# A change to a kernel

A Trainium2 kernel in raw Bass. Each change is traced through the code before it is run; then its result is given, and at the end why.

## The inputs

From the reference program:

~~~python
kernel_name = 'mk_vit_tower_postln_d2_tok_img1024_r4_194d34'
~~~

The reference program's inputs, by name, type and shape:

~~~text
x: float32 [8, 256, 64, 2]
L0_tok_log_dt: float32 [256]
L0_tok_inv_A_real: float32 [256, 64]
L0_tok_A_imag: float32 [256, 64]
L0_tok_B_ri: float32 [256, 64, 2]
L0_attn_Wqkv: float32 [256, 768]
L0_attn_Wout: float32 [256, 256]
L0_attn_head_scales: float32 [8]
L0_attn_head_dirs: float32 [8, 3]
L0_ffn_ln_g: float32 [256]
L0_ffn_ln_b: float32 [256]
L0_ffn_wq: float32 [256, 256]
L0_ffn_wk: float32 [256, 256]
L0_ffn_wv: float32 [256, 256]
L0_ffn_wo: float32 [256, 256]
L0_ffn_gate_w: float32 [8, 256]
L0_ffn_w1: float32 [8, 256, 1024]
L0_ffn_b1: float32 [8, 1024]
L0_ffn_w2: float32 [8, 1024, 256]
L0_ffn_b2: float32 [8, 256]
L1_attn_Wq: float32 [256, 128]
L1_attn_Wk: float32 [256, 128]
L1_attn_Wv: float32 [256, 256]
L1_attn_Wgk1: float32 [256, 16]
L1_attn_Wgk2: float32 [16, 128]
L1_attn_bgk2: float32 [128]
L1_attn_Wg: float32 [256, 256]
L1_attn_Wo: float32 [256, 256]
L1_attn_gw: float32 [64]
L1_ffn_W1: float32 [8, 256, 1024]
L1_ffn_b1: float32 [8, 1024]
L1_ffn_W2: float32 [8, 1024, 256]
L1_ffn_b2: float32 [8, 256]
L1_ffn_Wg: float32 [256, 8]
L1_ffn_bg: float32 [8]
~~~

## The kernel

This version passes the check below. Parts that the changes do not touch are left out, as marked.

~~~python
import numpy as np
from contextlib import ExitStack
import concourse.bass as bass
from concourse import mybir
fp32 = mybir.dt.float32
f32r = mybir.dt.float32r
bf16 = mybir.dt.bfloat16
i32 = mybir.dt.int32
u32 = mybir.dt.uint32
ALU = mybir.AluOpType
ACT = mybir.ActivationFunctionType
AX = mybir.AxisListType
P = 128
B, T, D = 8, 256, 256
N_STATE = 64
DC = D // P
LN_EPS = 1e-5
NEG = -1e30
class Counted:
    def __init__(self, eng, sem):
        self.eng, self.sem, self.n = eng, sem, 0
    def mark(self, ins):
        self.n += 1
        ins.then_inc(self.sem, 1)
        return ins
    def step(self, ins):
        self.mark(ins)
        self.eng.wait_ge(self.sem, self.n)
    def sync(self):
        if self.n:
            self.eng.wait_ge(self.sem, self.n)
class Weights:
    def __init__(self, nc, ctx, whole, io):
        def sb(name, shape):
            return ctx.enter_context(nc.sbuf_tensor(name, shape, fp32))
        def rows_view(ap):
            return ap.rearrange("(c p) n -> p c n", p=P)
        self.loaded = whole.enter_context(nc.semaphore("weights_loaded"))
# ... lines 39 to 50 left out
        def w_in(dst, src):
            self.loads.append((dst, src))
# ... lines 53 to 57 left out
        for dst, n in ((self.wq1, "wq"), (self.wk1, "wk"), (self.wv1, "wv"), (self.wo1, "wo")):
# ... lines 59 to 70 left out
def s4_tokens(nc, ctx, whole, x, log_dt, inv_a_real, a_imag, b_ri, h0, ident, xs, weights):
    CH, HF, NB, NA = B, T // P, 64, 4
    HP, NG = P, 4
    GT = HP // NG
    M = CH * NA
    J = P // M
    TI = GT // J
    def sb(name, shape, dt=fp32):
        return ctx.enter_context(nc.sbuf_tensor(name, shape, dt))
# ... lines 80 to 99 left out
    ps = [ctx.enter_context(nc.psum_tensor(f"s4_ps{i}", [P, 512], fp32)) for i in range(8)]
    def sem(n):
        return whole.enter_context(nc.semaphore(n))
# ... lines 103 to 108 left out
    steps, psteps, constants = sem("s4_steps"), sem("s4_psteps"), sem("s4_constants")
    NLOAD = 4
    NT = 2 + 2 * CH
# ... lines 112 to 114 left out
    def cb_part(i):
        return cb[:, i].rearrange("p c f n -> p f c n")
# ... lines 117 to 119 left out
        for _ in n:
# ... lines 121 to 259 left out
            def negate(g):
                act.wait_ge(strides, g + 1)
                if g >= 2:
                    act.wait_ge(banks_full, g - 1)
                nc.scalar.mul(csn[g % 2][:, :, :, :], cs[g % 2][:, 1], -1.0).then_inc(negated, 1)
# ... lines 265 to 301 left out
class Signals:
    def __init__(self, nc, ctx, prefix):
        self.nc, self.ctx, self.prefix, self.all = nc, ctx, prefix, {}
    def __call__(self, name):
        if name not in self.all:
            self.all[name] = self.ctx.enter_context(self.nc.semaphore(f"{self.prefix}_{name}"))
        return self.all[name]
    def runs(self):
        numbers = sorted(x.num for x in self.all.values())
        starts = [n for n in numbers if n - 1 not in numbers]
        ends = [n + 1 for n in numbers if n + 1 not in numbers]
        return [range(a, b) for a, b in zip(starts, ends)]
def rsqrt_steps(s, v, x, y, a):
    s.step(v.tensor_scalar(y.bitcast(i32), x.bitcast(i32), 1, None, ALU.logical_shift_right))
    s.step(v.tensor_scalar(y.bitcast(i32), y.bitcast(i32), -1.0, float(0x5F3759DF), ALU.mult, ALU.add))
    for _ in range(3):
        s.step(v.scalar_tensor_tensor(a, y, -0.5, y, ALU.mult, ALU.mult))
        s.step(v.tensor_tensor(a, a, x, ALU.mult))
        s.step(v.scalar_tensor_tensor(y, a, 1.5, y, ALU.add, ALU.mult))
class Attention:
    RING = 4
    def __init__(self, name, heads, dim, causal):
        self.name, self.heads, self.dim, self.causal = name, heads, dim, causal
        self.rows = 4 * dim
        self.lanes = P // (2 * self.rows) or 1
        self.slots = 4
        self.group = self.lanes * self.slots
        self.per_batch = heads // self.group
        self.groups = 2 * self.per_batch
        self.vw = 32 if dim < 32 else 64
        self.quad = P // self.vw
        self.units = self.groups * self.group
    def lane_slot(self, n):
        return n // self.slots, n % self.slots
    def due(self, u, lag):
        end = u - lag
        return [end // self.quad] if 0 <= end < self.units and end % self.quad == self.quad - 1 else []
AV_LAG = 2
OUT_LAG = AV_LAG + 2
NORM_LAG = OUT_LAG + 1
PT_RING = 8
WARM = {"a0_stack": 40, "a1_stack": 40, "h2_t": 40, "g_qk": 35, "p2_t": 30}
def main_loop(nc, ctx, whole, io, h0, x3, ident, weights):
    NTB = 4
    TOK = NTB * P
    PAIRS = B // 2
    F = 1024
    FT = F // P
    E_IT = 2
    NHG, DK, DV = 4, 32, 64
    att0 = Attention("a0", 8, 32, True)
    att1 = Attention("a1", 32, 8, False)
    def sb(name, shape, dt=fp32, c=ctx):
        return c.enter_context(nc.sbuf_tensor(name, shape, dt))
    def dram(name, shape):
        return nc.dram_tensor(name, shape, fp32).ap()
    wt = weights
    gp, gq = sb("gp", [P, DC, 8, 3]), sb("gq", [P, DC, 8])
    identb = sb("identb", [P, P], bf16)
    mask_s, mask_t = sb("mask_s", [P, 3 * P], bf16), sb("mask_t", [P, 3 * P], bf16)
    mask_g = sb("mask_g", [P, P])
    ones2 = sb("ones2", [2, P], f32r)
    onesr = sb("onesr", [P, T])
    ha, hb, yb, ob, vb = (sb(n, [P, NTB, D]) for n in ("ha", "hb", "yb", "ob", "vb"))
    tt = sb("tt", [P, DC, TOK])
# ... lines 367 to 371 left out
    kst = sb("kst", [P, 4, 4, T], f32r)
    vpad = {a.name: sb(f"vpad_{a.name}", [P, 2, 2, a.group, a.vw]) for a in (att0, att1)}
    mx = sb("mx", [P, 2, 2, 8])
    rc = sb("rc", [P, 8])
    rows_hl = sb("rows_hl", [8, 2, 2, T], f32r)
    acc = [sb(f"acc{i}", [P, T]) for i in range(2)]
    sd = sb("sd", [P, 2, D])
    shared = ExitStack()
    hl = {k: sb(k, [P, 2, TOK], f32r, shared) for k in ("q_hi", "q_lo", "k_hi", "k_lo")}
    qst = sb("qst", [P, 4, 4, T], f32r, shared)
    mrow = sb("mrow", [2, 3, 4, T], f32r, shared)
    pt = [sb(f"pt{i}", [P, 2 * T], fp32, shared) for i in range(PT_RING)]
    shared.close()
    sb("parts_kept", [P, 3, 2, TOK], f32r, shared)
# ... lines 386 to 393 left out
    dr = sb("dr", [P, 2])
    gb = sb("gb", [P, NTB, D])
    ps = [ctx.enter_context(nc.psum_tensor(f"ps{i}", [P, 512], fp32)) for i in range(8)]
    xs = {a.name: {k: dram(f"{a.name}_{k}_parts", (a.heads, 4, a.dim, TOK)) for k in "qk"} for a in (att0, att1)}
    sg = Signals(nc, ctx, "m")
    once = Signals(nc, whole, "w")
    done, go = once("done"), {k: once(f"go_{k}") for k in ("sp", "pe", "act", "pool")}
    constants, ready = once("constants"), once("ready")
    pair_io = once("pair_io")
    def pair_ready(j):
        return 64 * j + 32
    MAX_ROW = 96
    def q1_at(g, lane):
        return q1[:, 3 - g % 4, lane]
    block_ctx = ExitStack()
    block = block_ctx.enter_context(nc.Block())
    def rows_view(ap):
        return ap.rearrange("(c p) n -> p c n", p=P)
    @block.sync
    def _(sp):
        def attention_operands(a):
            hw = P // a.dim
            def parts_out(n):
                t, which = n // 2, "qk"[n % 2]
                order = ("hi", "lo", "hi", "lo") if which == "q" else ("hi", "lo", "lo", "hi")
                for part in range(4):
                    if part < 2:
                        sp.wait_ge(sg(f"{a.name}_{order[part]}"), n + 1)
                    sp.dma_start(xs[a.name][which][t * hw:(t + 1) * hw, part, :, :],
                                 hl[f"{which}_{order[part]}"][:, t, :].bitcast(fp32))\
                        .then_inc(sg(f"{a.name}_parts_out{t}"), 16)
            def stack(g):
                bb, g1 = g // a.per_batch, g % a.per_batch
                t = 2 * g1 // a.per_batch
                sp.wait_ge(sg(f"{a.name}_parts_out{t}"), 16 * 8)
                if g >= a.RING:
                    sp.wait_ge(sg(a.name + "_st_full"), (g - a.RING + 1) * a.group)
                if a.lanes > 1 and g < a.RING:
                    sp.wait_ge(sg("q1_zero"), 1 if g < a.RING - 1 else 2)
                for which, st in (("q", qst), ("k", kst)):
                    for lane in range(a.lanes):
                        h = g1 * a.group + lane * a.slots
                        src = xs[a.name][which][h:h + a.slots, :, :, bb * T:(bb + 1) * T]
                        dst = q1_at(g, lane) if which == "q" and a.lanes > 1 else st[:, g % a.RING]
                        sp.dma_start(dst[64 * lane:64 * lane + a.rows, :, :].bitcast(fp32),
                                     src.rearrange("h p d t -> (p d) h t"))\
                            .then_inc(sg(f"{a.name}_stack{g % a.RING}"), 16)
            def send_rows(gr):
                sp.wait_ge(sg(a.name + "_rows"), gr + 1)
                if a.lanes == 1 and gr >= 3:
                    sp.wait_ge(sg(a.name + "_st_full"), (gr - 2) * a.group)
                for lane in range(a.lanes):
                    for part in range(2):
                        row = MAX_ROW + part
                        dst = mrow[part:part + 1, gr % 3] if a.lanes == 1 else q1_at(gr, lane)[row:row + 1]
                        sp.dma_start(dst.bitcast(fp32), rows_hl[lane * a.slots:(lane + 1) * a.slots, gr % 2, part, :]
                                     .bitcast(fp32)).then_inc(sg(f"{a.name}_rows_in{gr % 2}"), 16)
            parts_out(0)
            parts_out(1)
            parts_out(2)
            parts_out(3)
            for g in range(a.RING):
                stack(g)
            for g in range(a.groups):
                send_rows(g)
                if g >= 2 and g + 2 < a.groups:
                    stack(g + 2)
        def load_pair(j):
            for bb in range(2):
                sp.dma_start(ha[:, 2 * bb:2 * bb + 2, :],
                             h0[:, j + PAIRS * bb, :].rearrange("(k p) d -> p k d", p=P))\
                    .then_inc(pair_io, 16)
        load_pair(0)
        with sp.Fori(0, PAIRS) as j:
# ... lines 468 to 471 left out
                             io["L0_ffn_b1"][E_IT * j + e].rearrange("(c p) -> c p", p=P)).then_inc(sg("w_in"), 16)
                sp.dma_start(b2b[:, e, :], io["L0_ffn_b2"][E_IT * j + e].partition_broadcast(P))\
                    .then_inc(sg("w_in"), 16)
            attention_operands(att0)
            attention_operands(att1)
            sp.wait_ge(sg("ha_free"), 1)
            load_pair((j + 1) % PAIRS)
# ... lines 479 to 484 left out
            sp.sem_clear(go["sp"])
        sp.wait_ge(pair_io, pair_ready(PAIRS))
    @block.gpsimd
    def _(pool):
        g = nc.gpsimd
        g.memset(onesr[:, :], 1.0).then_inc(constants, 1)
        g.tensor_copy(identb[:, :], ident[:, :]).then_inc(constants, 1)
        g.memset(mask_s[:, :], 0.0).then_inc(constants, 1)
        g.memset(mask_t[:, :], 0.0).then_inc(constants, 1)
# ... lines 494 to 507 left out
        for a in (att0, att1):
            for buf in range(2):
                for kt in range(2):
                    g.memset(vpad[a.name][:, buf, kt, :, a.dim:a.dim + 1], 1.0).then_inc(constants, 1)
        pool.wait_ge(constants, 21)
        def attention_feed(a):
            def pad_v(gr):
                bb, g1 = gr // a.per_batch, gr % a.per_batch
                if gr >= 2:
                    pool.wait_ge(sg(a.name + "_av_done"), (gr - 1) * a.group)
                for kt in range(2):
                    last = g.tensor_copy(
                        vpad[a.name][:, gr % 2, kt, :, 0:a.dim],
                        vb[:, 2 * bb + kt, g1 * a.group * a.dim:(g1 + 1) * a.group * a.dim]
                        .rearrange("p (h d) -> p h d", d=a.dim))
                last.then_inc(sg(a.name + "_padded"), 1)
            pool.wait_ge(sg(a.name + "_v"), 2)
            for gr in range(a.groups):
                pad_v(gr)
        with pool.Fori(0, PAIRS) as j:
            attention_feed(att0)
            pool.wait_ge(sg("a0_st_full"), att0.units)
            g.memset(kst[MAX_ROW:MAX_ROW + 2, :, :, :].bitcast(fp32), 1.0).then_inc(sg("ones_row"), 1)
            pool.wait_ge(sg("ones_row"), 1)
            g.memset(q1[:, 1:, :, :, :].bitcast(fp32), 0.0).then_inc(sg("q1_zero"), 1)
            pool.wait_ge(sg("a1_parts_out0"), 16 * 8)
# ... lines 534 to 542 left out
    def _(pe):
        mm = nc.tensor.matmul
        pe.wait_ge(ready, 1)
        def keep_warm(n, bank=5):
            for _ in range(n):
                mm(ps[bank][:, 0:3 * P], identb[:, :], mask_s[:, :], start=True, stop=True)
        def transposes(src, name, after=None):
            if after:
                keep_warm(WARM.get(name, 0))
                pe.wait_ge(*after)
            for c in range(DC):
                for tb in range(NTB):
                    last = nc.tensor.transpose(ps[c][:, tb * P:(tb + 1) * P], src[:, tb, c * P:(c + 1) * P],
                                               ident[:, :])
                last.then_inc(sg(name + "_full"), 1)
        def qkv(a, wq, wk, wv, name):
            pe.wait_ge(sg(name + "_ev"), 2)
            for n, (t, w) in enumerate(((0, wq), (0, wk), (1, wq), (1, wk))):
                for c in range(DC):
                    last = mm(ps[2 + n][:, :], w[:, c, t * P:(t + 1) * P], tt[:, c, :],
                              start=c == 0, stop=c == DC - 1)
                last.then_inc(sg(a.name + "_qk_full"), 1)
            for tb in range(NTB):
                for c in range(DC):
                    last = mm(ps[6 + tb // 2][:, (tb % 2) * D:(tb % 2 + 1) * D],
                              tt[:, c, tb * P:(tb + 1) * P], wv[:, c, :], start=c == 0, stop=c == DC - 1)
                if tb % 2:
                    last.then_inc(sg(a.name + "_v_full"), 1)
        def project(w, name, ob_ready):
            transposes(ob, name + "_t", ob_ready)
            pe.wait_ge(sg(name + "_t_ev"), 2)
            for tb in range(NTB):
                for c in range(DC):
                    last = mm(ps[2 + tb // 2][:, (tb % 2) * D:(tb % 2 + 1) * D],
                              tt[:, c, tb * P:(tb + 1) * P], w[:, c, :], start=c == 0, stop=c == DC - 1)
                if tb % 2:
                    last.then_inc(sg(name + "_full"), 1)
        def attention(a):
            n_ = a.name
            stack_dmas = 2 * a.lanes
            def scores(u):
                g, n = u // a.group, u % a.group
                lane, slot = a.lane_slot(n)
                if u >= 2:
                    pe.wait_ge(sg(n_ + "_max"), u - 1)
                q = qst[:, g % a.RING] if a.lanes == 1 else q1_at(g, lane)
                rows = a.rows if a.lanes == 1 else MAX_ROW
                for qb in range(2):
                    o = ps[u % 2][:, qb * T:(qb + 1) * T]
                    last = mm(o, q[0:rows, slot, qb * P:(qb + 1) * P], kst[0:rows, g % a.RING, slot, :],
                              start=True, stop=not a.causal)
                    if a.causal:
                        last = mm(o[:, qb * P:], identb[:, :], mask_s[:, P:3 * P - qb * P], start=False, stop=True)
                last.then_inc(sg(n_ + "_s_full"), 1)
            def scores_t(u):
                g, n = u // a.group, u % a.group
                lane, slot = a.lane_slot(n)
                if u >= 2:
                    pe.wait_ge(sg(n_ + "_exp"), u - 1)
                q = qst[:, g % a.RING] if a.lanes == 1 else q1_at(g, lane)
                rows = a.rows if a.lanes == 1 else MAX_ROW + 2
                for kt in range(2):
                    o = ps[2 + u % 2][:, kt * T:(kt + 1) * T]
                    last = mm(o, kst[0:rows, g % a.RING, slot, kt * P:(kt + 1) * P], q[0:rows, slot, :],
                              start=True, stop=a.lanes > 1)
                    if a.lanes == 1:
                        mm(o, ones2[:, :], mrow[:, g % 3, slot, :], start=False, stop=False)
                        last = mm(o[:, 0:(kt + 1) * P], identb[:, :], mask_t[:, P - kt * P:2 * P], start=False,
                                  stop=True)
                last.then_inc(sg(n_ + "_st_full"), 1)
            def values(k):
                if k >= 2:
                    pe.wait_ge(sg(n_ + "_acc"), k - 1)
                pe.wait_ge(sg(n_ + "_exp"), (k + 1) * a.quad)
                for kt in range(2):
                    q0 = P if a.causal and kt else 0
                    for i in range(a.quad):
                        u = k * a.quad + i
                        g, n = u // a.group, u % a.group
                        last = mm(ps[4 + k % 2][i * a.vw:(i + 1) * a.vw, q0:T], vpad[a.name][:, g % 2, kt, n, :],
                                  pt[u % PT_RING][:, kt * T + q0:(kt + 1) * T], start=kt == 0, stop=kt == 1)
                last.then_inc(sg(n_ + "_av_done"), a.quad)
            def outputs_t(k):
                pe.wait_ge(sg(n_ + "_acc"), k + 1)
                if k:
                    pe.wait_ge(sg(n_ + "_norm"), k)
                for qb in range(2):
                    last = nc.tensor.transpose(ps[7][:, qb * P:(qb + 1) * P],
                                               acc[k % 2][:, qb * P:(qb + 1) * P], ident[:, :])
                last.then_inc(sg(n_ + "_o_full"), 1)
            def maxima_t(g):
                pe.wait_ge(sg(n_ + "_max"), (g + 1) * a.group)
                if g:
                    pe.wait_ge(sg(n_ + "_rows"), g)
                for qb in range(2):
                    last = nc.tensor.transpose(ps[6][0:a.group, qb * P:(qb + 1) * P],
                                               mx[:, g % 2, qb, 0:a.group], ident[:, :])
                last.then_inc(sg(n_ + "_mt_full"), 1)
            def after_scores(u):
                for k in a.due(u, OUT_LAG):
                    outputs_t(k)
                for k in a.due(u, AV_LAG):
                    values(k)
            pe.wait_ge(constants, 21)
            pe.wait_ge(sg(n_ + "_v"), 2)
            if a.lanes > 1:
                pe.wait_ge(sg("ones_row"), 1)
            pe.wait_ge(sg(n_ + "_hi"), 4)
            pe.wait_ge(sg(n_ + "_lo"), 4)
            keep_warm(WARM[n_ + "_stack"])
            for p in range(a.groups + 2):
                gs, gt = p, p - 2
                if gs < a.groups:
                    pe.wait_ge(sg(f"{n_}_stack{gs % a.RING}"), 16 * stack_dmas * (gs // a.RING + 1))
                if gt >= 0:
                    pe.wait_ge(sg(f"{n_}_rows_in{gt % 2}"), 16 * 2 * a.lanes * (gt // 2 + 1))
                    pe.wait_ge(sg(n_ + "_padded"), gt + 1)
                for n in range(a.group):
                    if gt >= 0:
# ... lines 662 to 741 left out
        with pe.Fori(0, PAIRS) as j:
            transposes(ha, "h_t", (pair_io, pair_ready(j)))
            qkv(att0, wt.wqkv0[:, :, 0:D], wt.wqkv0[:, :, D:2 * D], wt.wqkv0[:, :, 2 * D:], "h_t")
            attention(att0)
            project(wt.wout0, "p0", (sg("a0_norm"), att0.units // att0.quad))
            transposes(ob, "xn_t", (sg("xn"), 1))
            qkv(att1, wt.wq1, wt.wk1, wt.wv1, "xn_t")
# ... lines 749 to 758 left out
    def _(act):
        sc = nc.scalar
        act.wait_ge(ready, 1)
        def transposed(name):
            act.wait_ge(sg(name + "_full"), 1)
            sc.copy(tt[:, 0, :], ps[0][:, :]).then_inc(sg(name + "_ev"), 1)
        def qkv(a):
            for n in range(4):
                act.wait_ge(sg(a.name + "_qk_full"), n + 1)
                sc.copy(hl[("q_hi", "k_hi")[n % 2]][:, n // 2, :], ps[2 + n][:, :]).then_inc(sg(a.name + "_hi"), 1)
            for n in range(2):
                act.wait_ge(sg(a.name + "_v_full"), n + 1)
                sc.copy(vb[:, 2 * n:2 * n + 2, :], ps[6 + n][:, :].rearrange("p (b d) -> p b d", b=2))\
                    .then_inc(sg(a.name + "_v"), 1)
        def attention(a):
            n_ = a.name
            def heads_out(k):
                act.wait_ge(sg(n_ + "_av_done"), (k + 1) * a.quad)
                if k >= 2:
                    act.wait_ge(sg(n_ + "_o_full"), k - 1)
                sc.copy(acc[k % 2][:, :], ps[4 + k % 2][:, 0:T]).then_inc(sg(n_ + "_acc"), 1)
            for u in range(a.units):
                act.wait_ge(sg(n_ + "_st_full"), u + 1)
                if u >= PT_RING:
                    act.wait_ge(sg(n_ + "_av_done"), u - PT_RING + 1)
                sc.activation(pt[u % PT_RING][:, :], ps[2 + u % 2][:, :], ACT.Exp).then_inc(sg(n_ + "_exp"), 1)
                for k in a.due(u, AV_LAG):
                    heads_out(k)
            for u in range(a.units, a.units + AV_LAG):
                for k in a.due(u, AV_LAG):
                    heads_out(k)
        def experts():
            act.wait_ge(sg("b1_full"), 1)
            sc.copy(b1c[:, :], ps[6][:, 0:E_IT * FT]).then_inc(sg("b1_ev"), 1)
            act.wait_ge(sg("b1_ev"), 1)
            for n in range(E_IT * FT // 2):
                act.wait_ge(sg("up_full"), n + 1)
                for i in range(2):
                    f = 2 * n + i
                    sc.activation(hid[:, f // FT, f % FT, :], ps[2 + n % 4][:, i * T:(i + 1) * T], ACT.Gelu,
                                  bias=b1c[:, f:f + 1]).then_inc(sg("up_ev"), 1)
        def linear_attention():
# ... lines 801 to 808 left out
            act.wait_ge(sg("g_z"), 1)
            sc.activation(ge[:, :], ge[:, :], ACT.Exp).then_inc(sg("g_a"), 1)
            act.wait_ge(sg("g_a"), 1)
            sc.activation(ge[:, :], ge[:, :], ACT.Ln, bias=1.0).then_inc(sg("g_a"), 1)
            act.wait_ge(sg("g_d"), 1)
            sc.activation(ge[:, :], gz[:, :], ACT.Exp).then_inc(sg("g_a"), 1)
            sc.activation(gm[:, :], gz[:, :], ACT.Exp, scale=-1.0).then_inc(sg("g_a"), 1)
            act.wait_ge(sg("g_vg"), 8)
            sc.activation(yb[:, :, :], gb[:, :, :], ACT.Exp, scale=-1.0).then_inc(sg("g_a"), 1)
            sc.activation(dr[:, :], dr[:, :], ACT.Exp).then_inc(sg("g_dr"), 1)
            act.wait_ge(sg("g_kt_full"), 1)
            sc.copy(kT[:, :, :], ps[6][:, 0:2 * P].rearrange("p (b k) -> p b k", b=2)).then_inc(sg("g_kt"), 1)
            for tb in range(NTB):
                act.wait_ge(sg("g_o_full"), tb + 1)
                sc.activation(hb[:, tb, :], ps[(0, 1, 6, 7)[tb]][:, 0:D], ACT.Square).then_inc(sg("g_sq"), 1)
        with act.Fori(0, PAIRS) as j:
            transposed("h_t")
            qkv(att0)
            attention(att0)
            transposed("p0_t")
            transposed("xn_t")
# ... lines 830 to 840 left out
    def _(dve):
# ... lines 842 to 852 left out
            s.step(v.tensor_scalar(wt.wqkv0[:, c, 0:D], wt.wqkv0[:, c, 0:D], att0.dim ** -0.5, None, ALU.mult))
            s.step(v.tensor_tensor(wq[:, c, :, 0:3], wq[:, c, :, 0:3], gp[:, c], ALU.add))
        s.step(v.tensor_scalar(wt.wq1[:, :, :], wt.wq1[:, :, :], att1.dim ** -0.5, None, ALU.mult))
        s.step(v.tensor_copy(ones2[:, :], onesr[0:2, 0:P]))
        v.tensor_copy(rc[:, 0:1], onesr[:, 0:1]).then_inc(ready, 1)
        s = None
        def transposed(name):
            dve.wait_ge(sg(name + "_full"), 2)
            v.tensor_copy(tt[:, 1, :], ps[1][:, :]).then_inc(sg(name + "_ev"), 1)
        def qkv(a):
            for n in range(4):
                dve.wait_ge(sg(a.name + "_hi"), n + 1)
                w = ("q", "k")[n % 2]
                v.tensor_tensor(hl[w + "_lo"][:, n // 2, :], ps[2 + n][:, :], hl[w + "_hi"][:, n // 2, :]
                                .bitcast(fp32), ALU.subtract).then_inc(sg(a.name + "_lo"), 1)
        def attention(a, s):
            n_ = a.name
            def maximum(u):
                g, n = u // a.group, u % a.group
                dve.wait_ge(sg(n_ + "_s_full"), u + 1)
                if n == 0 and g >= 2:
                    dve.wait_ge(sg(n_ + "_mt_full"), g - 1)
                v.tensor_reduce(mx[:, g % 2, :, n], ps[u % 2][:, :].rearrange("p (b k) -> p b k", b=2),
                                AX.X, ALU.max, negate=True).then_inc(sg(n_ + "_max"), 1)
            def rows(g):
                dve.wait_ge(sg(n_ + "_mt_full"), g + 1)
                if g >= 2:
                    dve.wait_ge(sg(f"{n_}_rows_in{g % 2}"), 16 * 2 * a.lanes * (g // 2))
                hi, lo = (rows_hl[0:a.group, g % 2, i, :] for i in range(2))
                s.step(v.tensor_copy(hi, ps[6][0:a.group, 0:T]))
                v.tensor_tensor(lo, ps[6][0:a.group, 0:T], hi.bitcast(fp32), ALU.subtract)\
                    .then_inc(sg(n_ + "_rows"), 1)
            def normalise(k):
                dve.wait_ge(sg(n_ + "_o_full"), k + 1)
                h = k * a.quad % a.heads
                bb = k * a.quad // a.heads
                o = ps[7][:, 0:2 * P].rearrange("p (b h w) -> p b h w", b=2, h=a.quad)
                s.step(v.reciprocal(rc[:, 0:2 * a.quad].rearrange("p (b h) -> p b h", b=2), o[:, :, :, a.dim]))
                v.tensor_tensor(ob[:, 2 * bb:2 * bb + 2, h * a.dim:(h + a.quad) * a.dim]
                                .rearrange("p b (h d) -> p b h d", h=a.quad), o[:, :, :, 0:a.dim],
                                rc[:, 0:2 * a.quad].rearrange("p (b h) -> p b h", b=2).unsqueeze(3)
                                .to_broadcast([P, 2, a.quad, a.dim]), ALU.mult).then_inc(sg(n_ + "_norm"), 1)
            for p in range(a.groups + 2):
                gs, gt = p, p - 2
                for n in range(a.group):
                    if gs < a.groups:
                        maximum(gs * a.group + n)
                    for k in a.due(gt * a.group + n, NORM_LAG):
                        normalise(k)
                if gs < a.groups:
                    rows(gs)
            for u in range(a.units, a.units + NORM_LAG):
                for k in a.due(u, NORM_LAG):
                    normalise(k)
        def normalised(s, src, dst, root):
            for tb in range(NTB):
                s.mark(v.tensor_scalar(dst[:, tb, :], src[:, tb, :], mv[:, tb, 0:1], root[:, tb:tb + 1],
                                       ALU.subtract, ALU.mult))
        def layernorm(s, src, dst):
            s.sync()
            for tb in range(NTB):
                s.mark(v.bn_aggr(mv[:, tb, :], stats[:, tb, :]))
            s.sync()
            x_, y_, a_ = (r[:, 0:NTB] for r in rs)
            s.step(v.tensor_scalar(x_, mv[:, :, 1], LN_EPS, None, ALU.add))
            rsqrt_steps(s, v, x_, y_, a_)
            if dst is not None:
                normalised(s, src, dst, rs[1])
                s.sync()
        def statistics(s, src, blocks):
            for tb in blocks:
                s.mark(v.bn_stats(stats[:, tb, :], src[:, tb, :]))
        def add_projection(s, name, resid, dst, normed):
            for n in range(2):
                dve.wait_ge(sg(name + "_full"), n + 1)
                s.step(v.tensor_tensor(dst[:, 2 * n:2 * n + 2, :],
                                       ps[2 + n][:, :].rearrange("p (b d) -> p b d", b=2),
                                       resid[:, 2 * n:2 * n + 2, :], ALU.add))
                if normed:
                    statistics(s, dst, (2 * n, 2 * n + 1))
        def signal(s, name):
            s.sync()
            dve.sem_inc(sg(name), 1)
        def experts(s):
            dve.wait_ge(sg("w_in"), 16 * 4 * E_IT)
            for e in range(E_IT):
                for bb in range(2):
                    s.mark(v.tensor_tensor(hb[:, 2 * bb + e, :], hb[:, 2 * bb + e, :], b2b[:, e, :], ALU.add))
            s.sync()
            for e in range(E_IT):
                for bb in range(2):
                    dve.wait_ge(sg("down_full"), 2 * e + bb + 1)
                    s.step(v.tensor_tensor(yb[:, 2 * bb + e, :], ps[(0, 1, 6, 7)[2 * e + bb]][:, 0:D],
                                           hb[:, 2 * bb + e, :], ALU.add))
                    statistics(s, yb, (2 * bb + e,))
# ... lines 948 to 972 left out
            v.tensor_tensor(ks[:, :], ps[3][:, :], gm[:, :], ALU.mult).then_inc(sg("g_qk"), 1)
# ... lines 974 to 1009 left out
        with dve.Fori(0, PAIRS) as j:
            s = Counted(dve, sg("dve_steps"))
            transposed("h_t")
            qkv(att0)
            attention(att0, s)
            transposed("p0_t")
            add_projection(s, "p0", ha, yb, True)
# ... lines 1017 to 1056 left out
def expert_mixture(nc, ctx, io, x3, xs, ys, out, ident):
    NTB = B * T // P
    E, F = 8, 1024
    FT = F // P
    GRP, NG = 4, NTB // 4
    TILES = xs.shape[0] // P
    HALF = F // 2
    KH = FT // 2
    XR = 4
    GR = 8
    def sb(name, shape, dt=fp32):
        return ctx.enter_context(nc.sbuf_tensor(name, shape, dt))
    sg = Signals(nc, ctx, "x")
    acc = sb("x_acc", [P, NTB, D])
# ... lines 1071 to 1081 left out
    before, ones = sb("x_before", [P, P]), sb("x_ones", [P, P])
# ... lines 1083 to 1089 left out
    slotf, slot = sb("x_slotf", [P, 2, NTB]), sb("x_slot", [P, 2, NTB], u32)
    stats, mv = sb("x_stats", [P, NTB, 6]), sb("x_mv", [P, NTB, 2])
    rs = [sb(f"x_rs{i}", [P, GRP]) for i in range(3)]
    ps = [ctx.enter_context(nc.psum_tensor(f"x_ps{i}", [P, 512], fp32)) for i in range(8)]
# ... lines 1094 to 1107 left out
            def load_tile(i):
                if i >= XR:
                    sp.wait_ge(sg("xt_full"), i - XR + 1)
                sp.dma_start(xt[:, i % XR, :], xs[i * P:(i + 1) * P, :]).then_inc(sg(f"xt_in{i % XR}"), 16)
# ... lines 1112 to 1153 left out
            def group_t(g):
                pe.wait_ge(sg(f"x_in{g}"), 16)
                if g >= 2:
                    for c in range(DC):
                        pe.wait_ge(sg(f"xT{c}"), g - 1)
                for c in range(DC):
                    for k in range(GRP):
                        last = tr(ps[g % 2 * 2 + c][:, k * P:(k + 1) * P], acc[:, g * GRP + k, c * P:(c + 1) * P],
                                  ident[:, :])
                    last.then_inc(sg("xT_full"), 1)
            def scores(g):
                for c in range(DC):
                    pe.wait_ge(sg(f"xT{c}"), g + 1)
                for k in range(GRP):
                    tb = g * GRP + k
                    for c in range(DC):
                        last = mm(ps[4][:, tb * E:(tb + 1) * E], xTr[:, g % 2, c, k * P:(k + 1) * P], wg[:, c, :],
                                  start=c == 0, stop=c == DC - 1)
                last.then_inc(sg("scores_full"), 1)
# ... lines 1173 to 1184 left out
            def rows_t(i):
                pe.wait_ge(sg(f"xt_in{i % XR}"), 16 * (i // XR + 1))
                if i >= 2:
                    pe.wait_ge(sg("xtT"), i - 1)
                for c in range(DC):
                    last = tr(ps[6 + i % 2][:, c * P:(c + 1) * P], xt[:, i % XR, c * P:(c + 1) * P], ident[:, :])
                last.then_inc(sg("xt_full"), 1)
# ... lines 1192 to 1239 left out
            def rows_in(i):
                act.wait_ge(sg("xt_full"), i + 1)
                if i >= 2:
                    act.wait_ge(sg("up_full"), 2 * (i - 1))
                sc.copy(xtT[:, i % 2, :, :], ps[6 + i % 2][:, 0:D].rearrange("p (c t) -> p c t", c=DC))\
                    .then_inc(sg("xtT"), 1)
# ... lines 1246 to 1264 left out
            def over(ap):
                return ap.unsqueeze(2).to_broadcast(shape)
# ... lines 1267 to 1373 left out
def two_layers(nc, io, out):
    h0 = nc.dram_tensor("h0", (T, B, D), fp32).ap()
    x3 = nc.dram_tensor("x3", (B, T, D), fp32).ap()
    TOP, E = 2, 8
    slots = ((TOP * B * T + E * (P - 1)) // P) * P
    xs = nc.dram_tensor("x_slots", (slots, D), fp32).ap()
    ys = nc.dram_tensor("y_slots", (slots, D), fp32).ap()
    with ExitStack() as whole:
        ident = whole.enter_context(nc.sbuf_tensor("ident", [P, P], fp32))
# ... lines 1383 to 1391 left out
_UNUSED = ("L0_ffn_gate_w",)
def kernel(**inputs):
# ... lines 1394 to 1397 left out
    for name, value in inputs.items():
# ... lines 1399 to 1404 left out
        io[name] = nc.dram_tensor(f"in_{name}", a.shape, mybir.dt.from_np(a.dtype), kind="ExternalInput").ap()
    out = nc.dram_tensor("out_h", (B, T, D), fp32, kind="ExternalOutput").ap()
# ... lines 1407 to 1409 left out
~~~

## The check

Each version is built for the chip and then run in the instruction-level simulator with its race detector on. The run must end, and the outputs must be finite and agree with the reference within bounds. A version can fail by a data race, a semaphore race, a deadlock, NaN or inf, wrong values, a read of memory that it has not written, or a refusal by the build. The simulator fills memory that was never written with NaN and refuses most reads of bytes that still belong to an earlier tile.

## Change 1, to the kernel above

~~~diff
--- before.py
+++ after.py
@@ -340,7 +340,7 @@
 OUT_LAG = AV_LAG + 2
 NORM_LAG = OUT_LAG + 1
 PT_RING = 8
-WARM = {"a0_stack": 40, "a1_stack": 40, "h2_t": 40, "g_qk": 35, "p2_t": 30}
+WARM = {"a1_stack": 40, "h2_t": 40, "g_qk": 35, "p2_t": 30}
 def main_loop(nc, ctx, whole, io, h0, x3, ident, weights):
     NTB = 4
     TOK = NTB * P
@@ -360,7 +360,7 @@
     identb = sb("identb", [P, P], bf16)
     mask_s, mask_t = sb("mask_s", [P, 3 * P], bf16), sb("mask_t", [P, 3 * P], bf16)
     mask_g = sb("mask_g", [P, P])
-    ones2 = sb("ones2", [2, P], f32r)
+    ones_r = sb("ones_r", [P, P], f32r)
     onesr = sb("onesr", [P, T])
     ha, hb, yb, ob, vb = (sb(n, [P, NTB, D]) for n in ("ha", "hb", "yb", "ob", "vb"))
     tt = sb("tt", [P, DC, TOK])
@@ -378,8 +378,10 @@
     sd = sb("sd", [P, 2, D])
     shared = ExitStack()
     hl = {k: sb(k, [P, 2, TOK], f32r, shared) for k in ("q_hi", "q_lo", "k_hi", "k_lo")}
-    qst = sb("qst", [P, 4, 4, T], f32r, shared)
-    mrow = sb("mrow", [2, 3, 4, T], f32r, shared)
+    qk0 = sb("qk0", [P, 2, DC, TOK], fp32, shared)
+    mrow = sb("mrow", [P, 3, T], f32r, shared)
+    mx3 = sb("mx3", [P, 2, 4, 3], fp32, shared)
+    sb("below_pt", [P, 17 * T], fp32, shared)
     pt = [sb(f"pt{i}", [P, 2 * T], fp32, shared) for i in range(PT_RING)]
     shared.close()
     sb("parts_kept", [P, 3, 2, TOK], f32r, shared)
@@ -394,7 +396,7 @@
     dr = sb("dr", [P, 2])
     gb = sb("gb", [P, NTB, D])
     ps = [ctx.enter_context(nc.psum_tensor(f"ps{i}", [P, 512], fp32)) for i in range(8)]
-    xs = {a.name: {k: dram(f"{a.name}_{k}_parts", (a.heads, 4, a.dim, TOK)) for k in "qk"} for a in (att0, att1)}
+    xs = {a.name: {k: dram(f"{a.name}_{k}_parts", (a.heads, 4, a.dim, TOK)) for k in "qk"} for a in (att1,)}
     sg = Signals(nc, ctx, "m")
     once = Signals(nc, whole, "w")
     done, go = once("done"), {k: once(f"go_{k}") for k in ("sp", "pe", "act", "pool")}
@@ -428,24 +430,22 @@
                 sp.wait_ge(sg(f"{a.name}_parts_out{t}"), 16 * 8)
                 if g >= a.RING:
                     sp.wait_ge(sg(a.name + "_st_full"), (g - a.RING + 1) * a.group)
-                if a.lanes > 1 and g < a.RING:
+                if g < a.RING:
                     sp.wait_ge(sg("q1_zero"), 1 if g < a.RING - 1 else 2)
-                for which, st in (("q", qst), ("k", kst)):
+                for which in "qk":
                     for lane in range(a.lanes):
                         h = g1 * a.group + lane * a.slots
                         src = xs[a.name][which][h:h + a.slots, :, :, bb * T:(bb + 1) * T]
-                        dst = q1_at(g, lane) if which == "q" and a.lanes > 1 else st[:, g % a.RING]
+                        dst = q1_at(g, lane) if which == "q" else kst[:, g % a.RING]
                         sp.dma_start(dst[64 * lane:64 * lane + a.rows, :, :].bitcast(fp32),
                                      src.rearrange("h p d t -> (p d) h t"))\
                             .then_inc(sg(f"{a.name}_stack{g % a.RING}"), 16)
             def send_rows(gr):
                 sp.wait_ge(sg(a.name + "_rows"), gr + 1)
-                if a.lanes == 1 and gr >= 3:
-                    sp.wait_ge(sg(a.name + "_st_full"), (gr - 2) * a.group)
                 for lane in range(a.lanes):
                     for part in range(2):
                         row = MAX_ROW + part
-                        dst = mrow[part:part + 1, gr % 3] if a.lanes == 1 else q1_at(gr, lane)[row:row + 1]
+                        dst = q1_at(gr, lane)[row:row + 1]
                         sp.dma_start(dst.bitcast(fp32), rows_hl[lane * a.slots:(lane + 1) * a.slots, gr % 2, part, :]
                                      .bitcast(fp32)).then_inc(sg(f"{a.name}_rows_in{gr % 2}"), 16)
             parts_out(0)
@@ -458,6 +458,13 @@
                 send_rows(g)
                 if g >= 2 and g + 2 < a.groups:
                     stack(g + 2)
+        def causal_rows(gr):
+            sp.wait_ge(sg("a0_rows"), gr + 1)
+            if gr >= 3:
+                sp.wait_ge(sg("a0_st_full"), (gr - 2) * att0.group)
+            for part in range(2):
+                sp.dma_start(mrow[part::32, gr % 3, :].bitcast(fp32),
+                             rows_hl[0:4, gr % 2, part, :].bitcast(fp32)).then_inc(sg(f"a0_rows_in{gr % 2}"), 16)
         def load_pair(j):
             for bb in range(2):
                 sp.dma_start(ha[:, 2 * bb:2 * bb + 2, :],
@@ -472,7 +479,8 @@
                              io["L0_ffn_b1"][E_IT * j + e].rearrange("(c p) -> c p", p=P)).then_inc(sg("w_in"), 16)
                 sp.dma_start(b2b[:, e, :], io["L0_ffn_b2"][E_IT * j + e].partition_broadcast(P))\
                     .then_inc(sg("w_in"), 16)
-            attention_operands(att0)
+            for gr in range(att0.groups):
+                causal_rows(gr)
             attention_operands(att1)
             sp.wait_ge(sg("ha_free"), 1)
             load_pair((j + 1) % PAIRS)
@@ -577,6 +585,96 @@
                               tt[:, c, tb * P:(tb + 1) * P], w[:, c, :], start=c == 0, stop=c == DC - 1)
                 if tb % 2:
                     last.then_inc(sg(name + "_full"), 1)
+        def causal_attention():
+            a = att0
+            def scores(u0):
+                g, t, bb = u0 // 4, u0 // 4 % 2, u0 // 8
+                c = bb * T
+                for u in (u0, u0 + 1):
+                    if u >= 2:
+                        pe.wait_ge(sg("a0_max"), u - 1)
+                for qb in range(2):
+                    for u in (u0, u0 + 1):
+                        r = slice(32 * (u % 4), 32 * (u % 4) + 32)
+                        mm(ps[u % 2][:, 0:P] if qb == 0 else ps[u % 2][:, P:3 * P],
+                           qk0[r, 0, t, c + qb * P:c + (qb + 1) * P], qk0[r, 1, t, c:c + (qb + 1) * P],
+                           start=qb == 0, stop=False, skip_group_check=True)
+                for u in (u0, u0 + 1):
+                    mm(ps[u % 2][:, :].rearrange("p (b k) -> p b k", b=2)[:, :, 0:P], identb[:, :],
+                       mask_s[:, P:2 * P].unsqueeze(1).to_broadcast([P, 2, P]), start=False, stop=True,
+                       skip_group_check=True).then_inc(sg("a0_s_full"), 1)
+            def scores_t(u0):
+                g, t, bb = u0 // 4, u0 // 4 % 2, u0 // 8
+                c = bb * T
+                for u in (u0, u0 + 1):
+                    if u >= 2:
+                        pe.wait_ge(sg("a0_exp"), u - 1)
+                for kt in range(2):
+                    cols = slice(0, T) if kt == 0 else slice(T, 3 * P)
+                    for u in (u0, u0 + 1):
+                        r = slice(32 * (u % 4), 32 * (u % 4) + 32)
+                        mm(ps[2 + u % 2][:, cols], qk0[r, 1, t, c + kt * P:c + (kt + 1) * P],
+                           qk0[r, 0, t, c + kt * P:c + T], start=kt == 0, stop=False, skip_group_check=True)
+                    for u in (u0, u0 + 1):
+                        r = slice(32 * (u % 4), 32 * (u % 4) + 2)
+                        mm(ps[2 + u % 2][:, cols], ones_r[r, :], mrow[r, g % 3, kt * P:T], start=False, stop=False,
+                           skip_group_check=True)
+                for u in (u0, u0 + 1):
+                    mm(ps[2 + u % 2][:, :].rearrange("p (b k) -> p b k", b=2)[:, :, 0:P], identb[:, :],
+                       mask_t[:, P:2 * P].unsqueeze(1).to_broadcast([P, 2, P]), start=False, stop=True,
+                       skip_group_check=True).then_inc(sg("a0_st_full"), 1)
+            def values(k):
+                if k >= 2:
+                    pe.wait_ge(sg("a0_acc"), k - 1)
+                pe.wait_ge(sg("a0_exp"), 2 * (k + 1))
+                for kt in range(2):
+                    for i in range(2):
+                        u = 2 * k + i
+                        last = mm(ps[4 + k % 2][i * 64:(i + 1) * 64, kt * P:T], vpad["a0"][:, u // 4 % 2, kt, u % 4, :],
+                                  pt[u % PT_RING][:, 0:T] if kt == 0 else pt[u % PT_RING][:, T:3 * P],
+                                  start=kt == 0, stop=kt == 1)
+                last.then_inc(sg("a0_av_done"), 2)
+            def outputs_t(k):
+                pe.wait_ge(sg("a0_acc"), k + 1)
+                if k:
+                    pe.wait_ge(sg("a0_norm"), k)
+                for qb in range(2):
+                    last = nc.tensor.transpose(ps[7][:, qb * P:(qb + 1) * P],
+                                               acc[k % 2][:, qb * P:(qb + 1) * P], ident[:, :])
+                last.then_inc(sg("a0_o_full"), 1)
+            def maxima_t(g):
+                pe.wait_ge(sg("a0_both"), g + 1)
+                if g:
+                    pe.wait_ge(sg("a0_rows"), g)
+                for qb in range(2):
+                    last = nc.tensor.transpose(ps[6][0:4, qb * P:(qb + 1) * P], mx3[:, g % 2, :, qb], ident[:, :])
+                last.then_inc(sg("a0_mt_full"), 1)
+            def after_scores(u):
+                for k in a.due(u, OUT_LAG):
+                    outputs_t(k)
+                for k in a.due(u, AV_LAG):
+                    values(k)
+            pe.wait_ge(constants, 21)
+            pe.wait_ge(sg("a0_v"), 2)
+            pe.wait_ge(sg("a0_q"), 2)
+            pe.wait_ge(sg("a0_k"), 2)
+            for p in range(a.groups + 2):
+                gs, gt = p, p - 2
+                if gt >= 0:
+                    pe.wait_ge(sg(f"a0_rows_in{gt % 2}"), 16 * 2 * (gt // 2 + 1))
+                    pe.wait_ge(sg("a0_padded"), gt + 1)
+                for n in (0, 2):
+                    if gt >= 0:
+                        scores_t(gt * 4 + n)
+                    if gs < a.groups:
+                        scores(gs * 4 + n)
+                    if gt >= 0:
+                        after_scores(gt * 4 + n)
+                        after_scores(gt * 4 + n + 1)
+                if gs < a.groups:
+                    maxima_t(gs)
+            for u in range(a.units, a.units + OUT_LAG):
+                after_scores(u)
         def attention(a):
             n_ = a.name
             stack_dmas = 2 * a.lanes
@@ -585,42 +683,33 @@
                 lane, slot = a.lane_slot(n)
                 if u >= 2:
                     pe.wait_ge(sg(n_ + "_max"), u - 1)
-                q = qst[:, g % a.RING] if a.lanes == 1 else q1_at(g, lane)
-                rows = a.rows if a.lanes == 1 else MAX_ROW
+                q = q1_at(g, lane)
                 for qb in range(2):
                     o = ps[u % 2][:, qb * T:(qb + 1) * T]
-                    last = mm(o, q[0:rows, slot, qb * P:(qb + 1) * P], kst[0:rows, g % a.RING, slot, :],
-                              start=True, stop=not a.causal)
-                    if a.causal:
-                        last = mm(o[:, qb * P:], identb[:, :], mask_s[:, P:3 * P - qb * P], start=False, stop=True)
+                    last = mm(o, q[0:MAX_ROW, slot, qb * P:(qb + 1) * P], kst[0:MAX_ROW, g % a.RING, slot, :],
+                              start=True, stop=True)
                 last.then_inc(sg(n_ + "_s_full"), 1)
             def scores_t(u):
                 g, n = u // a.group, u % a.group
                 lane, slot = a.lane_slot(n)
                 if u >= 2:
                     pe.wait_ge(sg(n_ + "_exp"), u - 1)
-                q = qst[:, g % a.RING] if a.lanes == 1 else q1_at(g, lane)
-                rows = a.rows if a.lanes == 1 else MAX_ROW + 2
+                q, rows = q1_at(g, lane), MAX_ROW + 2
                 for kt in range(2):
                     o = ps[2 + u % 2][:, kt * T:(kt + 1) * T]
                     last = mm(o, kst[0:rows, g % a.RING, slot, kt * P:(kt + 1) * P], q[0:rows, slot, :],
-                              start=True, stop=a.lanes > 1)
-                    if a.lanes == 1:
-                        mm(o, ones2[:, :], mrow[:, g % 3, slot, :], start=False, stop=False)
-                        last = mm(o[:, 0:(kt + 1) * P], identb[:, :], mask_t[:, P - kt * P:2 * P], start=False,
-                                  stop=True)
+                              start=True, stop=True)
                 last.then_inc(sg(n_ + "_st_full"), 1)
             def values(k):
                 if k >= 2:
                     pe.wait_ge(sg(n_ + "_acc"), k - 1)
                 pe.wait_ge(sg(n_ + "_exp"), (k + 1) * a.quad)
                 for kt in range(2):
-                    q0 = P if a.causal and kt else 0
                     for i in range(a.quad):
                         u = k * a.quad + i
                         g, n = u // a.group, u % a.group
-                        last = mm(ps[4 + k % 2][i * a.vw:(i + 1) * a.vw, q0:T], vpad[a.name][:, g % 2, kt, n, :],
-                                  pt[u % PT_RING][:, kt * T + q0:(kt + 1) * T], start=kt == 0, stop=kt == 1)
+                        last = mm(ps[4 + k % 2][i * a.vw:(i + 1) * a.vw, 0:T], vpad[a.name][:, g % 2, kt, n, :],
+                                  pt[u % PT_RING][:, kt * T:(kt + 1) * T], start=kt == 0, stop=kt == 1)
                 last.then_inc(sg(n_ + "_av_done"), a.quad)
             def outputs_t(k):
                 pe.wait_ge(sg(n_ + "_acc"), k + 1)
@@ -645,8 +734,7 @@
                     values(k)
             pe.wait_ge(constants, 21)
             pe.wait_ge(sg(n_ + "_v"), 2)
-            if a.lanes > 1:
-                pe.wait_ge(sg("ones_row"), 1)
+            pe.wait_ge(sg("ones_row"), 1)
             pe.wait_ge(sg(n_ + "_hi"), 4)
             pe.wait_ge(sg(n_ + "_lo"), 4)
             keep_warm(WARM[n_ + "_stack"])
@@ -742,7 +830,7 @@
         with pe.Fori(0, PAIRS) as j:
             transposes(ha, "h_t", (pair_io, pair_ready(j)))
             qkv(att0, wt.wqkv0[:, :, 0:D], wt.wqkv0[:, :, D:2 * D], wt.wqkv0[:, :, 2 * D:], "h_t")
-            attention(att0)
+            causal_attention()
             project(wt.wout0, "p0", (sg("a0_norm"), att0.units // att0.quad))
             transposes(ob, "xn_t", (sg("xn"), 1))
             qkv(att1, wt.wq1, wt.wk1, wt.wv1, "xn_t")
@@ -770,8 +858,17 @@
                 act.wait_ge(sg(a.name + "_v_full"), n + 1)
                 sc.copy(vb[:, 2 * n:2 * n + 2, :], ps[6 + n][:, :].rearrange("p (b d) -> p b d", b=2))\
                     .then_inc(sg(a.name + "_v"), 1)
+        def causal_qkv():
+            for t in range(2):
+                act.wait_ge(sg("a0_qk_full"), 2 * t + 1)
+                sc.copy(qk0[:, 0, t, :], ps[2 + 2 * t][:, :]).then_inc(sg("a0_q"), 1)
+            for n in range(2):
+                act.wait_ge(sg("a0_v_full"), n + 1)
+                sc.copy(vb[:, 2 * n:2 * n + 2, :], ps[6 + n][:, :].rearrange("p (b d) -> p b d", b=2))\
+                    .then_inc(sg("a0_v"), 1)
         def attention(a):
             n_ = a.name
+            wide = 3 * P if a.causal else 2 * T
             def heads_out(k):
                 act.wait_ge(sg(n_ + "_av_done"), (k + 1) * a.quad)
                 if k >= 2:
@@ -781,7 +878,7 @@
                 act.wait_ge(sg(n_ + "_st_full"), u + 1)
                 if u >= PT_RING:
                     act.wait_ge(sg(n_ + "_av_done"), u - PT_RING + 1)
-                sc.activation(pt[u % PT_RING][:, :], ps[2 + u % 2][:, :], ACT.Exp).then_inc(sg(n_ + "_exp"), 1)
+                sc.activation(pt[u % PT_RING][:, 0:wide], ps[2 + u % 2][:, 0:wide], ACT.Exp).then_inc(sg(n_ + "_exp"), 1)
                 for k in a.due(u, AV_LAG):
                     heads_out(k)
             for u in range(a.units, a.units + AV_LAG):
@@ -823,7 +920,7 @@
                 sc.activation(hb[:, tb, :], ps[(0, 1, 6, 7)[tb]][:, 0:D], ACT.Square).then_inc(sg("g_sq"), 1)
         with act.Fori(0, PAIRS) as j:
             transposed("h_t")
-            qkv(att0)
+            causal_qkv()
             attention(att0)
             transposed("p0_t")
             transposed("xn_t")
@@ -853,7 +950,7 @@
             s.step(v.tensor_scalar(wt.wqkv0[:, c, 0:D], wt.wqkv0[:, c, 0:D], att0.dim ** -0.5, None, ALU.mult))
             s.step(v.tensor_tensor(wq[:, c, :, 0:3], wq[:, c, :, 0:3], gp[:, c], ALU.add))
         s.step(v.tensor_scalar(wt.wq1[:, :, :], wt.wq1[:, :, :], att1.dim ** -0.5, None, ALU.mult))
-        s.step(v.tensor_copy(ones2[:, :], onesr[0:2, 0:P]))
+        s.step(v.tensor_copy(ones_r[:, :], onesr[:, 0:P]))
         v.tensor_copy(rc[:, 0:1], onesr[:, 0:1]).then_inc(ready, 1)
         s = None
         def transposed(name):
@@ -865,6 +962,10 @@
                 w = ("q", "k")[n % 2]
                 v.tensor_tensor(hl[w + "_lo"][:, n // 2, :], ps[2 + n][:, :], hl[w + "_hi"][:, n // 2, :]
                                 .bitcast(fp32), ALU.subtract).then_inc(sg(a.name + "_lo"), 1)
+        def causal_keys():
+            for t in range(2):
+                dve.wait_ge(sg("a0_qk_full"), 2 * t + 2)
+                v.tensor_copy(qk0[:, 1, t, :], ps[3 + 2 * t][:, :]).then_inc(sg("a0_k"), 1)
         def attention(a, s):
             n_ = a.name
             def maximum(u):
@@ -872,9 +973,17 @@
                 dve.wait_ge(sg(n_ + "_s_full"), u + 1)
                 if n == 0 and g >= 2:
                     dve.wait_ge(sg(n_ + "_mt_full"), g - 1)
+                if a.causal:
+                    v.tensor_reduce(mx3[:, g % 2, n, :], ps[u % 2][:, 0:3 * P].rearrange("p (b k) -> p b k", b=3),
+                                    AX.X, ALU.max, negate=True).then_inc(sg(n_ + "_max"), 1)
+                    return
                 v.tensor_reduce(mx[:, g % 2, :, n], ps[u % 2][:, :].rearrange("p (b k) -> p b k", b=2),
                                 AX.X, ALU.max, negate=True).then_inc(sg(n_ + "_max"), 1)
             def rows(g):
+                if a.causal:
+                    dve.wait_ge(sg(n_ + "_max"), (g + 1) * a.group)
+                    v.tensor_tensor(mx3[:, g % 2, :, 1], mx3[:, g % 2, :, 1], mx3[:, g % 2, :, 2], ALU.min)\
+                        .then_inc(sg(n_ + "_both"), 1)
                 dve.wait_ge(sg(n_ + "_mt_full"), g + 1)
                 if g >= 2:
                     dve.wait_ge(sg(f"{n_}_rows_in{g % 2}"), 16 * 2 * a.lanes * (g // 2))
@@ -1010,7 +1119,7 @@
         with dve.Fori(0, PAIRS) as j:
             s = Counted(dve, sg("dve_steps"))
             transposed("h_t")
-            qkv(att0)
+            causal_keys()
             attention(att0, s)
             transposed("p0_t")
             add_projection(s, "p0", ha, yb, True)
~~~

### Trace

1. The hunks, in order.
- `WARM` loses "a0_stack".
- `ones2` [2, P] becomes `ones_r` [P, P].
- In `shared`, `qst` and the old `mrow` go. `qk0`, `mrow` [P,3,T], `mx3` and `below_pt` come before `pt`.
- `xs` keeps only att1.
- SP: `stack` and `send_rows` lose their one-lane branches. `causal_rows` replaces `attention_operands(att0)`.
- PE: `causal_attention` on banks 0-7. `attention` is specialised for att1.
- ACT: `causal_qkv`, and an exp of width `wide`.
- DVE: the `ones_r` copy, `causal_keys`, and causal branches in `maximum` and `rows`.

2. Constants. For att0, rows = 128, lanes = 1, group = 4, per_batch = 2, groups = 4, vw = 64, quad = 2, units = 16. For att1, rows = 32, lanes = 2, group = 8, quad = 4. The only remaining lookup `WARM[n_ + "_stack"]` is in `attention(att1)`, and "a1_stack" is still there.

3. Shared layout, bytes per partition. Before: hl 16384, qst 16384, mrow 12288, so pt0 starts at 45056. After: hl 16384, qk0 8192, mrow 3072, mx3 96, below_pt 17408, so pt0 starts at 45152, 96 bytes later if unpadded. `parts_kept` takes 12288. The definition of `q1` is left out. From `q1_at`, four groups, two lanes, four slots and T columns give 32768 bytes. If it follows `parts_kept`, it ends at 45056, below pt. What follows it in lines 386 to 393 is left out, so the effect of the 96 bytes at the top cannot be settled.

4. Is `qk0` or `mrow` overwritten by the `q1` memset while live? Pool waits `sg("a0_st_full"), att0.units`, that is 16. `scores_t(14)` issues units 14 and 15 last, after every read of qk0 and mrow, and the Trainium skill states that MATMULs start and complete in program order. `maxima_t(3)` comes at p = 3, before the p = 4 `scores_t`. The wait on 16 therefore covers mx3 too.

5. Writers of `qk0`. PE fills banks 2, 3, 4, 5 with q0, k0, q1, k1. ACT copies banks 2 and 4 after `a0_qk_full` 1 and 3; DVE copies banks 3 and 5 after 2 and 4. PE waits `a0_q` 2, `a0_k` 2 and `a0_v` 2, which orders the operands and frees banks 2-7. Banks 0 and 1 were freed by the `h_t_ev` wait in `qkv`.

6. Scores. For u0 = 0: t = 0, bb = 0, row slices 0:32 and 32:64, banks 0 and 1. The qb = 0 product fills columns 0:128 with start; qb = 1 fills 128:384 without it. Does start=False add stale data? The first start clears the whole bank's bits, so columns 128:384 are overwritten. The mask lands on 0:128 and 256:384, the two diagonal blocks. For u0 = 6: t = 1, rows 64:96 and 96:128. For u0 = 14: bb = 1, c = 256. Among the 32-row products, different row tiles meet in one bank only across the `a0_max` wait; the pair itself uses two banks.

7. Maxima. `mx3[..., n, :]` holds three negated maxima over columns 0:384. `rows` waits `a0_max` at 4(g+1), takes the minimum of entries 1 and 2 and raises `a0_both`. The minimum of negatives is the right combination. `maxima_t` waits g+1. Reuse at g = 2 waits `a0_mt_full` 1, after group 0's transposes.

8. `causal_rows`: `mrow[part::32, gr % 3, :]` names partitions part, +32, +64, +96, and the source has four partitions. Dim 0 carries the step, so the later-dim prohibition is not touched. PE reads `[32*(u%4):+2]`: partition 32i and 32i+1 hold hi and lo. Group 3 reuses slot 0 after `a0_st_full` 4. Each parity semaphore gets 32 per group; DVE's wait of 32 before `rows(2)` precedes the next increments.

9. `scores_t` and values. kt = 0 fills 0:256 and kt = 1 fills 256:384; `mrow[r, g % 3, kt*P:T]` has widths 256 and 128. Exp reads 0:384, and `values` reads 0:256 and 256:384 into query columns 0:256 and 128:256. Nothing reads pt columns 384:512 in att0; att1 writes all 512.

10. Deadlock at p = 3: PE issues scores_t(4,5), scores(12,13), outputs_t(0), values(1), then scores_t(6,7), scores(14,15), outputs_t(1), values(2), maxima_t(3). `outputs_t(1)` needs `a0_norm` 1. DVE does maximum(14), then normalise(0), whose `a0_o_full` 1 is already issued. maximum(15) and rows(3) follow, releasing `a0_both` 4. ACT's heads_out(0) after exp 3 needs values(0), issued in p = 2. No cycle appears; the tail at units 16-20 drains the same chain.

11. What did the removed att0 stacking also provide? It wrote all 128 partitions of `kst`. Att1 writes `dst[64 * lane:64 * lane + a.rows]`, partitions 0:32 and 64:96, and Pool writes 96:98. But `scores` reads `kst[0:MAX_ROW, ...]`, so partitions 32:64 are read with no printed write in this loop.

12. Does that give NaN? The stationary `q1` rows 32:64 are zeroed, so finite bytes contribute zero, while NaN would spread to `a1` scores. kst is not part of `shared`, and its neighbours total tens of KiB. The s4 phase and the main loop each open eight full PSUM banks from a passed `ctx`, so the earlier context must have been closed and its SBUF is available again. Bytes left by s4 would be finite rather than unwritten. The s4 allocations, and lines 494 to 507 with nine of the 21 constants, are left out. The printed lines therefore show a lost initialiser but not that the bytes are NaN.

13. Remaining places. `ones_r` is written before `ready`, which PE waits for, and takes 512 bytes per partition as before. ACT's att1 write of hl no longer meets any att0 DMA. The operands at partition 96 are legal starts by the Trainium skill's 0/32/64/96 rule.

14. Weighing. The new causal path closes on order, banks and arithmetic. The riskiest access is att1's read of `kst` partitions 32:64. No printed line writes it, and only the zeros of `q1` make leftovers harmless. If those bytes were never written, the read itself is refused. Leftover s4 data is somewhat likelier, so a pass is forecast with little margin.

Verdict before the run: it passes the check (chance of passing: 55 in 100).

### Result

The version read memory that it had not written, or went out of bounds.

~~~text
RuntimeError: Attempt to read data for sbuf tensor kst (id: 92) accessed memory that's potentially conflicting with
  - s4_pw1 (line 79, 
~~~

## Trying a fix

Step 11 found it: `kst` partitions 32:64. The cut message names `s4_pw1` (line 79) as the earlier owner, so step 12's finite leftovers are refused before the zeros of `q1` matter. A Pool memset is needed; placed after constants 21, it disturbs no existing count.

~~~diff
--- before.py
+++ after.py
@@ -519,4 +519,6 @@
                     g.memset(vpad[a.name][:, buf, kt, :, a.dim:a.dim + 1], 1.0).then_inc(constants, 1)
         pool.wait_ge(constants, 21)
+        g.memset(kst[32:64, :, :, :].bitcast(fp32), 0.0).then_inc(constants, 1)
+        pool.wait_ge(constants, 22)
         def attention_feed(a):
             def pad_v(gr):
~~~

Pool waits for constants 22 before the loop, and PE reads `kst` only after Pool's later `ones_row` increment, so the zeros are ordered before every read. Increment 22 follows the 21 that the other waits count, so it races with none of them. No printed line of the loop writes partitions 32:64, so once is enough. The remaining risk is a left-out use of `constants`, or a later fault that this one hid. Chance of passing: 83 in 100.

The patched version passed the check.

The run confirms that giving `kst` 32:64 a writer removes the refused read and that nothing behind it fails this check; it was not run on a chip. The patch cures the fault and keeps all of the change. It gives up only a Pool memset and one wait before the loop. The two new lines were tested together. A place beside the `ones_row` memset, with every wait on that count raised, should also do, but it was not run.

## Why change 1 failed

The deciding rule comes from the check: most reads of bytes that still belong to an earlier tensor are refused, this matmul operand's included, whatever they hold and whatever they are multiplied by. Before the change, `attention_operands(att0)` stacked att0 with rows = 128, so `st[:, g % a.RING]` gave every partition of `kst` a value ahead of attention 1. The change dropped that call, and with it the initialiser.

On a chip those rows meet q1 rows that the q1 memsets zero, as far as printed, so finite leftovers contribute nothing; leftover NaN or inf bits would spread. Whether s4 leaves any is not shown, so harm is unclear. Not run.

The trace in hindsight. Steps 11 and 12 reached the cause, and step 12 closed it wrongly. It argued "Bytes left by s4 would be finite rather than unwritten" and asked only whether NaN arises. Having inferred that s4's SBUF is reused, the step already held the failure under the check's rule. Step 14 repeated the slip by weighing the zeros of `q1` as protection; zeros on the other operand do not stop a refused read.

The printed code was nearly enough: `kst[0:MAX_ROW, ...]` against `64 * lane + a.rows`, and the removed `st[:, g % a.RING]` as the only full-height printed writer. A left-out memset could have covered it; the run of the failing version ruled that out, and the patched version, which adds only that memset and its wait, passed.

Step 13's number is right: `ones2` [2, P] held the same 512 bytes per partition as `ones_r` [P, P]. The rule it cites for starts at partition 96 is the one for PE tile positions, which is where those operands are used.

To carry over. When a change removes a write to a buffer, compare every remaining read range of that buffer with the remaining writes, partition by partition; under this check, most reads of leftover finite bytes of an earlier tensor fail, even if multiplied by zero.
